# A change to a kernel

A Trainium2 kernel in raw Bass. Each change is traced through the code before it is run; then its result is given, and at the end why.

## The inputs

The reference program's inputs, by name, type and shape:

~~~text
x: float32 [16, 128, 128]
ctx_1024: float32 [16, 128, 128]
L0_xattn_Wq: float32 [128, 128]
L0_xattn_bq: float32 [128]
L0_xattn_Wk: float32 [128, 128]
L0_xattn_bk: float32 [128]
L0_xattn_Wv: float32 [128, 128]
L0_xattn_bv: float32 [128]
L0_xattn_Wo: float32 [128, 128]
L0_xattn_bo: float32 [128]
L0_ffn_Wqkv: float32 [6, 128, 3072]
L0_ffn_q_scale: float32 [6, 64]
L0_ffn_k_scale: float32 [6, 64]
L0_ffn_Wo: float32 [6, 1024, 128]
L0_ffn_ln_g: float32 [6, 128]
L0_ffn_ln_b: float32 [6, 128]
L0_ffn_W1: float32 [6, 128, 682]
L0_ffn_b1: float32 [6, 682]
L0_ffn_W2: float32 [6, 341, 128]
L0_ffn_b2: float32 [6, 128]
L1_xattn_Wq_c: float32 [128, 128]
L1_xattn_bq_c: float32 [128]
L1_xattn_Wk_s: float32 [128, 128]
L1_xattn_bk_s: float32 [128]
L1_xattn_Wv_s: float32 [128, 128]
L1_xattn_bv_s: float32 [128]
L1_xattn_Wq_s: float32 [128, 128]
L1_xattn_bq_s: float32 [128]
L1_xattn_Wk_c: float32 [128, 128]
L1_xattn_bk_c: float32 [128]
L1_xattn_Wv_c: float32 [128, 128]
L1_xattn_bv_c: float32 [128]
L1_xattn_Wg: float32 [128, 256]
L1_xattn_bg: float32 [128]
L1_ffn_wqkv: float32 [2, 128, 1536]
L1_ffn_q_scale: float32 [2, 64]
L1_ffn_k_scale: float32 [2, 64]
L1_ffn_wo: float32 [2, 512, 128]
L1_ffn_ln_g: float32 [2, 128]
L1_ffn_ln_b: float32 [2, 128]
L1_ffn_w1: float32 [2, 128, 682]
L1_ffn_b1: float32 [2, 682]
L1_ffn_w2: float32 [2, 341, 128]
L1_ffn_b2: float32 [2, 128]
~~~

## The kernel

This version passes the check below. Parts that the changes do not touch are left out, as marked.

~~~python
from contextlib import ExitStack
import numpy as np
import concourse.bass as bass
from concourse import mybir
ALU = mybir.AluOpType
ACT = mybir.ActivationFunctionType
F32 = mybir.dt.float32
I32 = mybir.dt.int32
BF16 = mybir.dt.bfloat16
AX = mybir.AxisListType
P = 128
NB = 16
TOK = NB * P
BLK = 512
NBLK = TOK // BLK
HU = 8
DH = 64
XH, XD = 16, 8
HID = int(P * 4 * 2 / 3)
CH = [(0, 128), (128, 128), (256, HID - 256)]
EPS = 1e-5
QK_SCALE = 8.0
MAGIC = float(0x5F3759DF)
MASKED = -1e30
RSQ = 11
UNROLL = 4
PEEL = 6
def rotary_constants(window):
    half = np.arange(0, DH, 2, dtype=np.float32)
    inv_freq = (1.0 / 10000.0 ** (half / DH)).astype(np.float32)
    t = np.arange(P, dtype=np.float32)
    freqs = t[:, None] * inv_freq[None, :]
    base = (half + np.float32(0.4 * DH)) / np.float32(1.4 * DH)
    power = (t - P // 2) / np.float32(window // 2)
    scale = base[None, :] ** power[:, None]
    two = lambda a: np.concatenate([a, a], -1)
    cos, sin, scale = two(np.cos(freqs)), np.sin(freqs), two(scale)
    sin = np.concatenate([-sin, sin], -1)
    return [a.astype(np.float32) for a in (QK_SCALE * cos * scale, QK_SCALE * sin * scale, cos / scale, sin / scale)]
def mask_constant(window):
    i, j = np.arange(P)[:, None], np.arange(P)[None, :]
    return np.where((i < j) | (i > j + window) | (j < (i // window - 1) * window), np.float32(MASKED), np.float32(0))
class Step:
    def __init__(self, units, base, c, r=None):
        self.units, self.base, self.c, self.r = units, base, c, r
    @property
    def parity(self):
        return self.c % 2
    def has(self, lag):
        return self.r is not None or 0 <= self.c - lag < self.units
    def count(self, lag):
        n = self.c + 1 - lag
        if self.r is not None:
            n = self.r * UNROLL + n
        return self.base + n
    def unit(self, lag):
        return self.c - lag if self.r is None else self.r * UNROLL + (self.c - lag)
    def half(self, lag):
        n = self.c - lag
        return (n // 2 if self.r is None else self.r * (UNROLL // 2) + n // 2), n % 2
    def wait(self, eng, sem, lag):
        if self.has(lag):
            eng.wait_ge(sem, self.count(lag))
def run_steps(eng, units, base, last_lag, step, after=None):
    for c in range(PEEL):
        step(Step(units, base, c))
    with eng.Fori(0, (units - PEEL - 2) // UNROLL) as r:
        for c in range(PEEL, PEEL + UNROLL):
            step(Step(units, base, c, r))
    for c in range(units - 2, units + last_lag):
        step(Step(units, base, c))
        if after and c >= units - 1:
            after(c - units)
def build(nc, A, out):
# ... lines 75 to 78 left out
    c_vmask = const("c_vmask", np.tile(np.repeat(np.eye(HU), XD, 1).reshape(1, -1), (P, 1)).astype(np.float32))
    c_head = const("c_head", (np.arange(P)[:, None] // XD == np.arange(XH)[None, :]).astype(np.float32))
    with ExitStack() as ctx:
        sb = lambda name, shape, dt=F32: ctx.enter_context(nc.sbuf_tensor(name, shape, dt))
        sem = lambda name: ctx.enter_context(nc.semaphore(name))
        bank = [ctx.enter_context(nc.psum_tensor(f"bank{i}", [P, BLK], F32)) for i in range(8)]
        bank4 = [b[:].rearrange("p (a n) -> p a n", a=4) for b in bank]
        ident = sb("ident", [P, P])
        ident_b = sb("ident_b", [P, P], BF16)
        mean_w = sb("mean_w", [P, P])
        rot_c = [sb(f"rot_c{n}", [P, 4, DH]) for n in range(2)]
        mask_f = sb("mask_f", [P, 2, P])
        mask_b = sb("mask_b", [P, 2, 4, P], BF16)
        head_m = sb("head_m", [P, XH])
        v_mask = sb("v_mask", [P, HU, HU * XD])
        wqkv = sb("wqkv", [P, 3 * 1024])
        wo = sb("wo", [P, 8, P])
        w1 = sb("w1", [P, 2 * HID])
        w2 = sb("w2", [P, 3, P])
        b1 = sb("b1", [P, 6])
        lnp = sb("lnp", [P, 3])
        qks = sb("qks", [P, 2, DH])
        rot = sb("rot", [P, 4, DH])
        xw = sb("xw", [P, 3, P])
        xwo = sb("xwo", [DH, 2, P])
        xb = sb("xb", [P, 3])
        xbv = sb("xbv", [DH, 2])
        yw_in = sb("yw_in", [P, 8, P])
        yw = sb("yw", [P, 8, P])
        yb = sb("yb", [P, 7])
        base_x = sb("base_x", [P, TOK])
        z = sb("z", [P, TOK])
# ... lines 111 to 116 left out
        x_q, x_k, x_v = (big[:, i * TOK:(i + 1) * TOK] for i in range(3))
        xk_s = [big[:, 3 * TOK + i * HU * P:3 * TOK + (i + 1) * HU * P].rearrange("p (h t) -> p h t", h=HU) for i in range(2)]
        xv_s = [big[:, 4 * TOK + i * HU * DH:4 * TOK + (i + 1) * HU * DH].rearrange("p (h t) -> p h t", h=HU) for i in range(2)]
        gl = [big[:, i * BLK:(i + 1) * BLK] for i in range(2)]
        hid = [big[:, i * BLK:(i + 1) * BLK] for i in range(2, 5)]
        y_qk = big[:, 0:4 * TOK].rearrange("p (a n) -> p a n", a=4)
        y_v = big[:, 4 * TOK:6 * TOK].rearrange("p (b a n) -> p b a n", b=NB, a=2)
        y_ctx = big[:, 6 * TOK:8 * TOK].rearrange("p (a n) -> p a n", a=2)
        hs = [sb(f"hs{i}", [P, P]) for i in range(2)]
        hv = [sb(f"hv{i}", [P, P]) for i in range(2)]
        v_s = [sb(f"v_s{i}", [P, HU, DH]) for i in range(2)]
        sq = [sb(f"sq{i}", [P, HU, DH]) for i in range(2)]
        rc = [[sb(f"rc{i}{j}", [P, HU, DH]) for j in range(2)] for i in range(2)]
        rs = [[sb(f"rs{i}{j}", [P, HU, DH]) for j in range(2)] for i in range(2)]
        ss = sb("ss", [P, 2 * HU])
        ssc = sb("ssc", [P, 2 * HU])
        nt_y = [sb(f"nt_y{i}", [P, 2 * HU]) for i in range(3)]
        nt_a = sb("nt_a", [P, 2 * HU])
        nt_b = sb("nt_b", [P, 2 * HU])
        rnorm = [sb(f"rnorm{i}", [P, 2 * HU]) for i in range(2)]
        q_t = sb("q_t", [P, 4, P])
        k_blk = sb("k_blk", [P, 4, 2, P])
        xq_s = [sb(f"xq_s{i}", [P, P]) for i in range(2)]
        nmx2 = [sb(f"nmx{i}", [P, HU]) for i in range(2)]
        nmx = nmx2[0]
        rsum = sb("rsum", [P, HU])
        rinv = sb("rinv", [P, HU])
        xbq = sb("xbq", [P, 1])
        rstd = sb("rstd", [P, NB])
        lt_s = sb("lt_s", [P, NB])
        lt_y = [sb(f"lt_y{i}", [P, NB]) for i in range(3)]
        lt_a = sb("lt_a", [P, NB])
        lt_b = sb("lt_b", [P, NB])
        prob = [[sb(f"prob{g}", [P, 4, P])[:] for g in range(2)],
                [big[:, 6 * TOK + g * BLK:6 * TOK + (g + 1) * BLK].rearrange("p (h t) -> p h t", h=4) for g in range(2)]]
        prob_t = [sb(f"prob_t{g}", [P, 4, P]) for g in range(2)]
        o_tok = sb("o_tok", [P, HU * DH])
        o_t = sb("o_t", [P, 4, P])
        yq_s = sb("yq_s", [P, 2, 2, P])
        ld_c, ld_x, ld_xw, ld_yw = sem("ld_c"), sem("ld_x"), sem("ld_xw"), sem("ld_yw")
        ld_qkv, ld_rot, ld_wo, ld_ff = sem("ld_qkv"), sem("ld_rot"), sem("ld_wo"), sem("ld_ff")
        c_act, c_pool = sem("c_act"), sem("c_pool")
        in_ps, in_dve, in_act = sem("in_ps"), sem("in_dve"), sem("in_act")
        out_ps, out_dve, out_st = sem("out_ps"), sem("out_dve"), sem("out_st")
        LN = {n: sem("ln_" + n) for n in "mean cen sq var varl bc xn aff".split()}
        ln_rsqrt = sem("ln_rsqrt")
        lnl_rsqrt = sem("lnl_rsqrt")
        FF = {n: sem("ff_" + n) for n in "lo hi sq ag gelu hid y z outer".split()}
        XP = {n: sem("xp_" + n) for n in "q k v qe ke ve bq".split()}
        YP = {n: sem("yp_" + n) for n in "w we qk qke v ve g gd gm sg s mx sh ex rs pt pte o rr on ot ote qs".split()}
        COMMON = "s0 s1 mx0 mx1 ex0 ex1 ri0 ri1 pn0 pn1 pt0 pt1 pe0 pe1 o ote y res".split()
        X0 = {n: sem("x0_" + n) for n in COMMON + "kp qp vp".split()}
        AT = {n: sem("at_" + n) for n in COMMON + "hs hv q k v sqq sqk ve rq rk ssq ssk aq ak mq mk qt kt qte kta ktb rot".split()}
        NT = [sem(f"nt{i}") for i in range(11)]
        NETS = [dict(idx=0, H=16, depth=6, units=32, base0=0, ff0=0, ln0=2, pre="L0_ffn_",
                     Wqkv="Wqkv", Wo="Wo", W1="W1", W2="W2"),
                dict(idx=1, H=8, depth=2, units=16, base0=192, ff0=6, ln0=10, pre="L1_ffn_",
                     Wqkv="wqkv", Wo="wo", W1="w1", W2="w2")]
        def batch_of(net_idx, st, lag):
            return st.half(lag)[0] if net_idx == 0 else st.unit(lag)
        def pe_mean(k, o, src):
            nc.tensor.matmul(bank[o][:], mean_w[:], src[:, k * BLK:(k + 1) * BLK], start=True, stop=True
                             ).then_inc(LN["mean"], 1)
        def pe_var(k, o):
            for b in range(4 * k, 4 * k + 4):
                mm = nc.tensor.matmul(bank[o][:, 2 * b:2 * b + 2], dev[:, b * P:(b + 1) * P], mean_w[:, 0:2],
                                      start=True, stop=True)
            return mm
        def pe_broadcast(k, o):
            for j in range(4):
                b = 4 * k + j
                mm = nc.tensor.transpose(bank4[o][:, j, :], rstd[:, b:b + 1].to_broadcast([P, P]), ident[:])
            mm.then_inc(LN["bc"], 1)
        def ln_pe(pe, m, src, ready):
            for k in range(NBLK):
                ready(pe, k)
                pe_mean(k, k, src)
            for k in range(NBLK):
                pe.wait_ge(LN["sq"], m * 4 + (k + 1))
                mm = pe_var(k, 4)
            mm.then_inc(LN["var"], 1)
            pe.wait_ge(ln_rsqrt, (m + 1) * RSQ)
            for k in range(NBLK):
                pe_broadcast(k, 4 + k)
        def act_square(act, m, k, steps=1):
            b = slice(k * BLK, (k + 1) * BLK)
            act.wait_ge(LN["cen"], m * 4 + (k + 1))
            nc.scalar.activation(dev[:, b], cen[:, b], ACT.Square).then_inc(LN["sq"], steps)
        def ln_act(act, m):
            for k in range(NBLK):
                act_square(act, m, k)
        def dve_centre(dve, m, k, o, src):
            b = slice(k * BLK, (k + 1) * BLK)
            dve.wait_ge(LN["mean"], m * 4 + (k + 1))
            nc.vector.tensor_tensor(cen[:, b], src[:, b], bank[o][:], ALU.subtract).then_inc(LN["cen"], 1)
        def rsqrt(dve, i, before, var_sem, T, o, b0, b1_):
# ... lines 213 to 222 left out
            else:
# ... lines 224 to 227 left out
                elif part == 1:
                    ins = nc.vector.tensor_tensor(lt_b[:, c], lt_a[:, c], lt_s[:, c], ALU.mult)
                else:
                    dst = lt_y[n + 1] if n < 2 else rstd
                    ins = nc.vector.scalar_tensor_tensor(out=dst[:, c], in0=lt_b[:, c], scalar=1.5, in1=y,
                                                         op0=ALU.add, op1=ALU.mult)
            ins.then_inc(T, 1)
        def dve_normalise(dve, m, k, o, dst, affine):
            b = slice(k * BLK, (k + 1) * BLK)
            dve.wait_ge(LN["bc"], m * 4 + (k + 1))
            nc.vector.tensor_tensor(dst[:, b], cen[:, b], bank[o][:], ALU.mult).then_inc(LN["xn"], 1)
            if affine:
                dve.wait_ge(LN["xn"], m * 4 + (k + 1))
                nc.vector.tensor_scalar(dst[:, b], dst[:, b], lnp[:, 0:1], lnp[:, 1:2],
                                        ALU.mult, ALU.add).then_inc(LN["aff"], 1)
        def ln_dve(dve, m, src, dst, affine):
            for k in range(NBLK):
                dve_centre(dve, m, k, k, src)
            for i in range(RSQ):
                rsqrt(dve, i, m, LN["var"], ln_rsqrt, 4, 0, NB)
            for k in range(NBLK):
                dve_normalise(dve, m, k, 4 + k, dst, affine)
        def score_bank(S, p, g):
            return g if S is X0 and p == 0 else 3 + g
        def pe_probs_t(pe, st, S, lc):
            if st.has(lc + 2):
                p = st.half(lc + 2)[1]
                st.wait(pe, S["pn0"], lc + 2)
                if S is AT and st.has(lc):
                    st.wait(pe, S["qte"], lc)
                else:
                    st.wait(pe, S["pe0"], lc + 3)
                for h in range(4):
                    mm = nc.tensor.transpose(bank4[5][:, h, :], prob[p][0][:, h, :], ident[:])
                mm.then_inc(S["pt0"], 1)
                st.wait(pe, S["pn1"], lc + 2)
                if S is AT and st.has(lc):
                    st.wait(pe, S["kta"], lc)
                    st.wait(pe, S["ktb"], lc)
                else:
                    st.wait(pe, S["pe1"], lc + 3)
                for h in range(4):
                    mm = nc.tensor.transpose(bank4[6][:, h, :], prob[p][1][:, h, :], ident[:])
                mm.then_inc(S["pt1"], 1)
        def pe_values(pe, st, S, lc):
            if st.has(lc + 2):
                p = st.half(lc + 2)[1]
                st.wait(pe, S["pe0"], lc + 2)
                if S is AT:
                    st.wait(pe, S["ve"], lc + 2)
                else:
                    st.wait(pe, S["vp"], lc + 2)
                st.wait(pe, S["res"], lc + 3)
                for h in range(HU):
                    if h == 4:
                        st.wait(pe, S["pe1"], lc + 2)
                    pt = prob_t[h // 4][:, h % 4, :]
                    if S is AT:
                        a = DH * (h % 2)
                        mm = nc.tensor.matmul(bank4[7][a:a + DH, h // 2, :], v_s[p][:, h, :], pt, start=True, stop=True)
                    else:
                        mm = nc.tensor.matmul(bank4[7][0:DH, 0, :], xv_s[p][:, h, :], pt,
                                              start=(h == 0), stop=(h == HU - 1))
                mm.then_inc(S["o"], 1)
        def pe_project(pe, st, S, lc, net=0):
            if st.has(lc + 2):
                st.wait(pe, S["ote"], lc + 2)
                p = st.half(lc + 2)[1]
                if S is AT:
                    for j in range(4):
                        mm = nc.tensor.matmul(bank4[7][:, 0, :], wo[:, (4 * p if net == 0 else 0) + j, :],
                                              o_t[:, j, :], start=(j == 0), stop=(j == 3))
                else:
                    mm = nc.tensor.matmul(bank4[7][:, 0, :], xwo[:, p, :], o_t[0:DH, 0, :], start=True, stop=True)
                mm.then_inc(S["y"], 1)
        def act_probs_t(act, st, S, lc):
            if st.has(lc + 2):
                for g in range(2):
                    st.wait(act, S["pt%d" % g], lc + 2)
                    st.wait(act, S["o"], lc + 3)
                    nc.scalar.activation(prob_t[g][:], bank4[5 + g], ACT.Copy).then_inc(S["pe%d" % g], 1)
        def act_outputs(act, st, S, lc):
            if st.has(lc + 2):
                st.wait(act, S["o"], lc + 2)
                st.wait(act, S["y"], lc + 3)
                if S is AT:
                    nc.scalar.activation(o_t[:], bank4[7], ACT.Copy).then_inc(S["ote"], 1)
                else:
                    p = st.half(lc + 2)[1]
                    nc.scalar.activation(o_t[0:DH, 0, :], bank4[7][0:DH, 0, :], ACT.Identity,
                                         bias=xbv[:, p:p + 1]).then_inc(S["ote"], 1)
        def act_exp(act, st, S, lc, g):
            if st.has(lc + 1):
                st.wait(act, S["mx%d" % g], lc + 1)
                p = st.half(lc + 1)[1]
                st.wait(act, S["pt%d" % g], lc + 3)
                st.wait(act, S["ri%d" % g], lc + 2)
                for h in range(4):
                    ins = nc.scalar.activation(prob[p][g][:, h, :], bank4[score_bank(S, p, g)][:, h, :], ACT.Exp,
                                               bias=nmx2[p][:, 4 * g + h:4 * g + h + 1],
                                               accum_out=rsum[:, 4 * g + h:4 * g + h + 1])
                ins.then_inc(S["ex%d" % g], 1)
        def dve_max(dve, st, S, lc, g):
            if st.has(lc):
                st.wait(dve, S["s%d" % g], lc)
                p = st.half(lc)[1]
                nc.vector.tensor_reduce(nmx2[p][:, 4 * g:4 * g + 4], bank4[score_bank(S, p, g)], AX.X, ALU.max, negate=True
                                        ).then_inc(S["mx%d" % g], 1)
        def dve_rinv(dve, st, S, lc, g):
            if st.has(lc + 1):
                st.wait(dve, S["ex%d" % g], lc + 1)
                st.wait(dve, S["pn%d" % g], lc + 2)
                nc.vector.reciprocal(rinv[:, 4 * g:4 * g + 4], rsum[:, 4 * g:4 * g + 4]).then_inc(S["ri%d" % g], 1)
        def pool_divide(pool, st, S, lc, g):
            if st.has(lc + 1):
                st.wait(pool, S["ri%d" % g], lc + 1)
                p = st.half(lc + 1)[1]
                nc.gpsimd.tensor_tensor(prob[p][g], prob[p][g],
                                        rinv[:, 4 * g:4 * g + 4].unsqueeze(2).to_broadcast([P, 4, P]),
                                        ALU.mult).then_inc(S["pn%d" % g], 1)
        def dve_residual(dve, st, S, lc, lag, net=0):
# ... lines 349 to 365 left out
        def _(sp):
            sp.dma_start(cen[:].rearrange("p (b d) -> p b d", b=NB), A["x"].rearrange("b t d -> t b d")).then_inc(ld_x, 16)
            sp.dma_start(dev[:].rearrange("p (b d) -> p b d", b=NB), A["ctx_1024"].rearrange("b t d -> t b d")).then_inc(ld_x, 16)
            sp.dma_start(ident[:], c_ident).then_inc(ld_c, 16)
            for n in range(2):
                sp.dma_start(rot_c[n][:], c_rot[n].rearrange("p (a d) -> p a d", a=4)).then_inc(ld_c, 16)
            sp.dma_start(mask_f[:], c_mask.rearrange("p (a d) -> p a d", a=2)).then_inc(ld_c, 16)
            sp.dma_start(head_m[:], c_head).then_inc(ld_c, 16)
            sp.dma_start(v_mask[:], c_vmask.rearrange("p (h d) -> p h d", h=HU)).then_inc(ld_c, 16)
            col = lambda a: a.rearrange("(p o) -> p o", o=1)
            for i, n in enumerate(("Wq", "Wk", "Wv")):
                sp.dma_start(xw[:, i, :], A["L0_xattn_" + n]).then_inc(ld_xw, 16)
            sp.dma_start(xwo[:], A["L0_xattn_Wo"].rearrange("(a p) n -> p a n", a=2)).then_inc(ld_xw, 16)
            for i, n in enumerate(("bq", "bk", "bo")):
                sp.dma_start(xb[:, i:i + 1], col(A["L0_xattn_" + n])).then_inc(ld_xw, 16)
            for i in range(2):
                sp.dma_start(xbv[:, i:i + 1], col(A["L0_xattn_bv"][i * DH:(i + 1) * DH])).then_inc(ld_xw, 16)
            def load_layer(net, layer, first):
                pre, units = net["pre"], net["units"]
                inner = net["H"] * DH
                n_units = None if first and net["idx"] == 0 else net["base0"] + (0 if first else layer * units)
                n_ff = None if n_units is None else (net["ff0"] + (0 if first else layer)) * 4
                n_rot = None if n_units is None else net["ff0"] + (0 if first else layer)
                if n_units is not None:
                    sp.wait_ge(AT["v"], n_units)
                sp.dma_start(wqkv[:, 0:3 * inner], A[pre + net["Wqkv"]][layer]).then_inc(ld_qkv, 16)
                if n_rot is not None:
                    sp.wait_ge(AT["rot"], n_rot)
                for i, n in enumerate(("q_scale", "k_scale")):
                    sp.dma_start(qks[:, i, :], A[pre + n][layer].rearrange("(o d) -> o d", o=1).to_broadcast([P, DH])
                                 ).then_inc(ld_rot, 16)
                if n_units is not None:
                    sp.wait_ge(AT["y"], n_units)
                sp.dma_start(wo[:, 0:inner // P, :], A[pre + net["Wo"]][layer].rearrange("(j p) n -> p j n", p=P)
                             ).then_inc(ld_wo, 16)
                if n_ff is not None:
                    sp.wait_ge(FF["z"], n_ff)
                ff = [(w1[:], A[pre + net["W1"]][layer])]
                w2_, b1_ = A[pre + net["W2"]][layer], A[pre + "b1"][layer]
                ff.append((w2[:, 0:2, :], w2_[0:256, :].rearrange("(j p) n -> p j n", p=P)))
                ff.append((w2[0:CH[2][1], 2, :], w2_[256:HID, :]))
                for part in range(2):
                    for c, (o, w) in enumerate(CH):
                        ff.append((b1[0:w, 3 * part + c:3 * part + c + 1], col(b1_[part * HID + o:part * HID + o + w])))
                for i, n in enumerate(("ln_g", "ln_b", "b2")):
                    ff.append((lnp[:, i:i + 1], col(A[pre + n][layer])))
                assert len(ff) == 12
                for dst, src in ff:
                    sp.dma_start(dst, src).then_inc(ld_ff, 16)
            net = NETS[0]
            load_layer(net, 0, True)
            names = ["Wq_c", "Wk_s", "Wq_s", "Wk_c", "Wv_s", "Wv_c"]
            for i, n in enumerate(names):
                sp.dma_start(yw_in[:, i, :], A["L1_xattn_" + n]).then_inc(ld_yw, 16)
                sp.dma_start(yb[:, i:i + 1], col(A["L1_xattn_b" + n[1:]])).then_inc(ld_yw, 16)
            sp.dma_start(yw_in[:, 6:8, :], A["L1_xattn_Wg"].rearrange("o (a i) -> o a i", a=2)).then_inc(ld_yw, 16)
            sp.dma_start(yb[:, 6:7], col(A["L1_xattn_bg"])).then_inc(ld_yw, 16)
            with sp.Fori(1, net["depth"]) as layer:
                load_layer(net, layer, False)
            net = NETS[1]
            load_layer(net, 0, True)
            with sp.Fori(1, net["depth"]) as layer:
                load_layer(net, layer, False)
            sp.wait_ge(out_dve, NBLK)
            sp.dma_start(out.rearrange("b t d -> t b d"), cen[:].rearrange("p (b d) -> p b d", b=NB)).then_inc(out_st, 16)
            sp.wait_ge(out_st, 16)
        @block.tensor
        def _(pe):
# ... lines 434 to 460 left out
            def x0_step(st):
                if st.c == 1 and st.r is None:
                    pe.wait_ge(XP["ve"], NBLK)
                    pe.wait_ge(XP["ke"], NBLK)
                pe_probs_t(pe, st, X0, 1)
                if st.has(1):
# ... lines 467 to 469 left out
                    for g in range(2):
                        st.wait(pe, X0["ex%d" % g], 3)
                        nc.tensor.matmul(bank[score_bank(X0, p, g)][:], xq_s[p][:], xk_s[p][:, 4 * g:4 * g + 4, :],
                                         start=True, stop=True).then_inc(X0["s%d" % g], 1)
                pe_values(pe, st, X0, 1)
                pe_project(pe, st, X0, 1)
            run_steps(pe, 32, 0, 3, x0_step)
            def transformer(net):
                ni, units, inner = net["idx"], net["units"], net["H"] * DH
                def steps(base, layer):
                    def step(st):
                        if st.has(2):
                            p = st.half(2)[1]
                            st.wait(pe, AT["mq"], 2)
                            st.wait(pe, AT["pe0"], 5)
                            for j in range(4):
                                mm = nc.tensor.transpose(
                                    bank4[5][:, j, :], rc[0][p][:].rearrange("p h d -> p (h d)")[:, j * P:(j + 1) * P], ident[:])
                            mm.then_inc(AT["qt"], 1)
                            st.wait(pe, AT["mk"], 2)
                            st.wait(pe, AT["pe1"], 5)
                            for j in range(4):
                                mm = nc.tensor.transpose(
                                    bank4[6][:, j, :], rc[1][p][:].rearrange("p h d -> p (h d)")[:, j * P:(j + 1) * P], ident[:])
                            mm.then_inc(AT["kt"], 1)
                        if st.has(0):
                            p = st.parity
                            if st.c == 0 and st.r is None:
                                pe.wait_ge(ld_qkv, (layer + (net["ff0"] + 1)) * 16)
                            st.wait(pe, AT["hs"], 0)
                            o = 512 * p if ni == 0 else 0
                            st.wait(pe, AT["sqq"], 1)
                            nc.tensor.matmul(bank[0][:], hs[p][:], wqkv[:, o:o + 512], start=True, stop=True).then_inc(AT["q"], 1)
                            st.wait(pe, AT["sqk"], 1)
                            nc.tensor.matmul(bank[1][:], hs[p][:], wqkv[:, inner + o:inner + o + 512], start=True, stop=True).then_inc(AT["k"], 1)
                        pe_probs_t(pe, st, AT, 2)
                        if st.has(3):
                            p = st.half(3)[1]
                            o = 2 * inner + (512 * p if ni == 0 else 0)
                            st.wait(pe, AT["hv"], 3)
                            st.wait(pe, AT["ve"], 4)
                            nc.tensor.matmul(bank[2][:], hv[p][:], wqkv[:, o:o + 512], start=True, stop=True).then_inc(AT["v"], 1)
                        pe_values(pe, st, AT, 2)
                        if st.has(2):
                            st.wait(pe, AT["qte"], 2)
                            st.wait(pe, AT["kta"], 2)
                            st.wait(pe, AT["ktb"], 2)
                            for g in range(2):
                                st.wait(pe, AT["ex%d" % g], 3)
                                for j in range(2):
                                    pair = bank[3 + g][:, 256 * j:256 * j + 256]
                                    nc.tensor.matmul(pair, ident_b[:], mask_b[:, ni, 2 * j:2 * j + 2], start=True, stop=False)
                                    mm = nc.tensor.matmul(pair, q_t[:, 2 * g + j, :], k_blk[:, 2 * g + j], start=False, stop=True)
                                mm.then_inc(AT["s%d" % g], 1)
                        if st.c == 4 and st.r is None:
                            pe.wait_ge(ld_wo, (layer + (net["ff0"] + 1)) * 16)
                        pe_project(pe, st, AT, 2, ni)
                    f, m = layer + net["ff0"], layer + net["ln0"]
                    def after(n):
                        if n == 0:
                            for k in range(3):
                                pe.wait_ge(FF["lo"], f * 4 + (k + 1))
                                pe.wait_ge(FF["hi"], f * 4 + (k + 1))
                                if k == 2:
                                    pe.wait_ge(LN["cen"], m * 4 + 1)
                                pe_mean(k, k % 2, shifted_f)
                        if n == 1:
                            for k in range(3):
                                pe.wait_ge(FF["sq"], f * 3 + max(2, k + 1))
                                mm = pe_var(k, 1)
                            mm.then_inc(LN["var"], 1)
                        if n == 2:
                            pe.wait_ge(ln_rsqrt, (m + 1) * RSQ)
                            for k in range(3):
                                if k == 2:
                                    pe.wait_ge(LN["xn"], m * 4 + 1)
                                pe_broadcast(k, k % 2)
                    run_steps(pe, units, base, 4, step, after)
                def feed_forward(layer):
                    f, m = layer + net["ff0"], layer + net["ln0"]
                    pe.wait_ge(ld_ff, (f + 1) * 192)
                    def down(i):
                        k, c = divmod(i, 3)
                        w = CH[c][1]
                        pe.wait_ge(FF["hid"], f * 12 + (i + 1))
                        mm = nc.tensor.matmul(bank[4 + k][:], w2[0:w, c, :], hid[i % 3][0:w, :], start=(c == 0), stop=(c == 2))
                        if c == 2:
                            mm.then_inc(FF["y"], 1)
                    for i in range(3 * NBLK):
# ... lines 559 to 565 left out
                        nc.tensor.matmul(bank[2 + i % 2][0:w, :], w1[:, HID + o:HID + o + w], x, start=True, stop=True)
                        nc.tensor.matmul(bank[i % 2][0:w, :], w1[:, o:o + w], x, start=True, stop=True).then_inc(FF["ag"], 1)
                        if i >= 2:
                            down(i - 2)
# ... lines 570 to 606 left out
            for b2 in range(NB // 2):
                if b2 >= 2:
                    pe.wait_ge(YP["ve"], b2 - 1)
                for j in range(2):
                    b = 2 * b2 + j
# ... lines 612 to 615 left out
            pe.wait_ge(YP["qke"], 16)
            pe.wait_ge(YP["ve"], 8)
            def y_scores(it):
                pe.wait_ge(YP["qs"], it + 1)
                for j in range(2):
                    for a in range(2):
                        ks = y_qk[:, 2 * a + 1, :].rearrange("p (b t) -> p b t", b=NB)[:, it * 2 + j, :]
                        mm = nc.tensor.matmul(bank4[3][:, 2 * j + a, :], yq_s[:, j, a, :], ks, start=True, stop=True)
                mm.then_inc(YP["s"], 1)
            def y_rest(it, scores_next):
                cnt = it + 1
                pe.wait_ge(YP["ex"], cnt)
                for i in range(4):
                    mm = nc.tensor.transpose(bank4[4][:, i, :], prob[0][0][:, i, :], ident[:])
                mm.then_inc(YP["pt"], 1)
                if scores_next:
                    y_scores(it + 1)
# ... lines 633 to 660 left out
        def _(act):
            act.wait_ge(ld_c, 96)
            nc.scalar.activation(ident_b[:], ident[:], ACT.Copy).then_inc(c_act, 1)
            for n in range(2):
                nc.scalar.activation(mask_b[:, n], mask_f[:, n, :].unsqueeze(1).to_broadcast([P, 4, P]), ACT.Copy
                                     ).then_inc(c_act, 1)
            for k in range(NBLK):
                act.wait_ge(in_ps, NBLK + k + 1)
                nc.scalar.activation(ctx_t[:, k * BLK:(k + 1) * BLK], bank[4 + k][:], ACT.Copy).then_inc(in_act, 1)
            ln_act(act, 0)
            act.wait_ge(ld_xw, 9 * 16)
# ... lines 672 to 676 left out
            for k in range(NBLK):
                act.wait_ge(XP["v"], k + 1)
                nc.scalar.activation(x_v[:, k * BLK:(k + 1) * BLK], bank[k][:], ACT.Copy).then_inc(XP["ve"], 1)
            def x0_step(st):
                act_exp(act, st, X0, 1, 0)
                act_probs_t(act, st, X0, 1)
                act_exp(act, st, X0, 1, 1)
                act_outputs(act, st, X0, 1)
            run_steps(act, 32, 0, 3, x0_step)
            def transformer(net):
                ni, units = net["idx"], net["units"]
                def step(st):
                    act_exp(act, st, AT, 2, 0)
                    if st.has(2):
                        st.wait(act, AT["qt"], 2)
                        st.wait(act, AT["s1"], 3)
                        nc.scalar.activation(q_t[:], bank4[5], ACT.Copy).then_inc(AT["qte"], 1)
                        st.wait(act, AT["kt"], 2)
                        nc.scalar.activation(k_blk[0:DH, :, 0, :], bank4[6][0:DH], ACT.Copy).then_inc(AT["kta"], 1)
                        nc.scalar.activation(k_blk[DH:P, :, 1, :], bank4[6][DH:P], ACT.Copy).then_inc(AT["ktb"], 1)
                    act_probs_t(act, st, AT, 2)
                    if st.has(0):
                        st.wait(act, AT["rq"], 0)
                        st.wait(act, AT["ssq"], 1)
                        nc.scalar.activation(sq[0][:].rearrange("p h d -> p (h d)"), bank[0][:], ACT.Square).then_inc(AT["sqq"], 1)
                        st.wait(act, AT["rk"], 0)
                        st.wait(act, AT["ssk"], 1)
                        nc.scalar.activation(sq[1][:].rearrange("p h d -> p (h d)"), bank[1][:], ACT.Square).then_inc(AT["sqk"], 1)
                    act_exp(act, st, AT, 2, 1)
                    act_outputs(act, st, AT, 2)
                    if st.has(3):
                        st.wait(act, AT["v"], 3)
                        st.wait(act, AT["o"], 5)
                        nc.scalar.activation(v_s[st.half(3)[1]][:].rearrange("p h d -> p (h d)"), bank[2][:],
                                             ACT.Copy).then_inc(AT["ve"], 1)
                ln_act(act, net["ln0"] - 1)
                with act.Fori(0, net["depth"]) as layer:
                    f, m = layer + net["ff0"], layer + net["ln0"]
                    base = layer * units + net["base0"]
                    zb = z[:].rearrange("p (b t) -> p b t", b=NB)
                    def shift_up(k):
                        nc.scalar.activation(shifted[DH:P, 4 * k:4 * k + 4, 1:P], zb[DH:P, 4 * k:4 * k + 4, 0:P - 1],
                                             ACT.Copy).then_inc(FF["hi"], 1)
                    def after(n):
                        if n == -1:
                            act.wait_ge(AT["res"], base + 3 * units // 4)
                            for k in range(3):
                                shift_up(k)
# ... lines 725 to 740 left out
            for g in range(2):
                act.wait_ge(YP["w"], g + 1)
                nc.scalar.activation(yw[:, 4 * g:4 * g + 4, :], bank4[g], ACT.Copy).then_inc(YP["we"], 1)
            for n in range(16):
                act.wait_ge(YP["qk"], n + 1)
                nc.scalar.activation(y_qk[:, n // 4, (n % 4) * BLK:(n % 4 + 1) * BLK], bank[2 + n % 6][:], ACT.Identity,
                                     bias=yb[:, n // 4:n // 4 + 1]).then_inc(YP["qke"], 1)
            for b2 in range(NB // 2):
                act.wait_ge(YP["v"], b2 + 1)
                nc.scalar.activation(y_v[:, 2 * b2:2 * b2 + 2].rearrange("p b a n -> p (b a) n"), bank4[b2 % 2], ACT.Copy
                                     ).then_inc(YP["ve"], 1)
            with act.Fori(0, NB // 2) as it:
                cnt = it + 1
                act.wait_ge(YP["sh"], cnt)
                nc.scalar.activation(prob[0][0], prob[0][0], ACT.Exp, scale=float(1 / np.sqrt(P))).then_inc(YP["ex"], 1)
                act.wait_ge(YP["pt"], cnt)
                nc.scalar.activation(prob_t[0][:], bank4[4], ACT.Copy).then_inc(YP["pte"], 1)
                act.wait_ge(YP["ot"], cnt)
                src = bank4[6].rearrange("p (j a) n -> p j a n", j=2)
                for a in range(2):
                    dst = y_ctx[:, a, :].rearrange("p (i n) -> p i n", i=NB // 2)[:, it, :].rearrange("p (j n) -> p j n", j=2)
                    nc.scalar.activation(dst, src[:, :, a, :], ACT.Identity, bias=yb[:, 4 + a:5 + a]).then_inc(YP["ote"], 1)
            for k in range(NBLK):
                act.wait_ge(YP["g"], k + 1)
                nc.scalar.activation(dev[:, k * BLK:(k + 1) * BLK], bank[k][:], ACT.Sigmoid, bias=yb[:, 6:7]
                                     ).then_inc(YP["sg"], 1)
            transformer(NETS[1])
        @block.gpsimd
        def _(pool):
            nc.gpsimd.memset(mean_w[:], 1.0 / P).then_inc(c_pool, 1)
            for i in range(2):
                nc.gpsimd.memset(hs[i][:], 0.0)
                nc.gpsimd.memset(hv[i][:], 0.0)
            nc.gpsimd.memset(k_blk[:], 0.0)
            nc.gpsimd.memset(shifted[:], 0.0)
            pool.wait_ge(ld_c, 96)
            pool.wait_ge(XP["qe"], NBLK)
            pool.wait_ge(XP["ve"], NBLK)
            def x0_step(st):
                if st.has(0):
                    st.wait(pool, X0["s1"], 2)
                if st.has(2):
                    st.wait(pool, X0["o"], 4)
                pool_divide(pool, st, X0, 1, 0)
                if st.has(0):
                    b, p = st.half(0)
                    nc.gpsimd.tensor_copy(xq_s[p][:], x_q.rearrange("p (b t) -> p b t", b=NB)[:, b, :]
                                          ).then_inc(X0["qp"], 1)
                if st.has(2):
                    b, p = st.half(2)
                    nc.gpsimd.tensor_tensor(
                        xv_s[p], x_v.rearrange("p (b t) -> p b t", b=NB)[:, b, DH * p:DH * p + DH].unsqueeze(1)
                        .to_broadcast([P, HU, DH]), v_mask[:], ALU.mult).then_inc(X0["vp"], 1)
                pool_divide(pool, st, X0, 1, 1)
            run_steps(pool, 32, 0, 3, x0_step)
            def transformer(net):
                ni, units = net["idx"], net["units"]
                def step(st):
                    if st.has(1):
                        p = st.half(1)[1]
                        st.wait(pool, NT[10], 1)
                        for i, (a, m) in enumerate((("aq", "mq"), ("ak", "mk"))):
                            st.wait(pool, AT[a], 1)
                            nc.gpsimd.tensor_tensor(rc[i][p][:], rc[i][p][:],
                                                    rnorm[p][:, HU * i:HU * i + HU].unsqueeze(2).to_broadcast([P, HU, DH]),
                                                    ALU.mult).then_inc(AT[m], 1)
                    pool_divide(pool, st, AT, 2, 0)
                    if st.has(0):
                        p = st.parity
                        for i, (r_, a) in enumerate((("rq", "aq"), ("rk", "ak"))):
                            st.wait(pool, AT[r_], 0)
                            nc.gpsimd.tensor_tensor(rc[i][p][:], rc[i][p][:], rs[i][p][:], ALU.add).then_inc(AT[a], 1)
                    pool_divide(pool, st, AT, 2, 1)
                with pool.Fori(0, net["depth"]) as layer:
                    m = layer + net["ln0"]
                    def after(n):
                        if n == 0:
                            for k in range(3):
                                b = slice(k * BLK, (k + 1) * BLK)
                                pool.wait_ge(LN["cen"], m * 4 + (k + 1))
                                nc.gpsimd.tensor_tensor(dev[:, b], cen[:, b], cen[:, b], ALU.mult).then_inc(FF["sq"], 1)
                    run_steps(pool, units, layer * units + net["base0"], 4, step, after)
            transformer(NETS[0])
# ... lines 824 to 832 left out
        def _(dve):
# ... lines 834 to 861 left out
            def newton(st, i):
# ... lines 863 to 866 left out
                if i == 0:
                    st.wait(dve, AT["ssq"], 0)
                    st.wait(dve, AT["ssk"], 0)
                    ins = nc.vector.tensor_scalar(ssc[:], ss[:], 1e-24, None, ALU.max)
                elif i == 1:
                    ins = nc.vector.tensor_scalar(nt_y[0][:].bitcast(I32), ssc[:].bitcast(I32), -0.5, MAGIC, ALU.mult, ALU.add)
                else:
# ... lines 874 to 881 left out
                    else:
                        if n == 2:
                            st.wait(dve, AT["mk"], 2)
                        ins = nc.vector.scalar_tensor_tensor(out=dst[:], in0=nt_b[:], scalar=1.5, in1=y[:],
                                                             op0=ALU.add, op1=ALU.mult)
                ins.then_inc(NT[i], 1)
            def rotate(st, i):
                if not st.has(0):
                    return
                p = st.parity
                st.wait(dve, AT["q" if i == 0 else "k"], 0)
                st.wait(dve, AT["qt" if i == 0 else "kt"], 2)
                src = bank[i][:].rearrange("p (h d) -> p h d", h=HU)
                nc.vector.tensor_tensor(rc[i][p][:], src, rot[:, 2 * i, :].unsqueeze(1).to_broadcast([P, HU, DH]), ALU.mult)
                hd = DH // 2
                for a in range(2):
                    dst = rs[i][p][:, :, a * hd:(a + 1) * hd]
                    ins = nc.vector.tensor_tensor(dst, src[:, :, (1 - a) * hd:(2 - a) * hd],
                                                  rot[:, 2 * i + 1, a * hd:(a + 1) * hd].unsqueeze(1).to_broadcast([P, HU, hd]),
                                                  ALU.mult)
                ins.then_inc(AT["rq" if i == 0 else "rk"], 1)
            def sum_squares(st, i):
                if st.has(0):
                    st.wait(dve, AT["sqq" if i == 0 else "sqk"], 0)
                    nc.vector.tensor_reduce(ss[:, HU * i:HU * i + HU], sq[i][:], AX.X, ALU.add
                                            ).then_inc(AT["ssq" if i == 0 else "ssk"], 1)
            def transformer(net):
                ni, units = net["idx"], net["units"]
                zb = z[:].rearrange("p (b t) -> p b t", b=NB)
                def shift(st, lag, dst, sem_, free, free_lag):
                    if not st.has(lag):
                        return
                    b = batch_of(ni, st, lag)
                    p = (st.c - lag) % 2
                    st.wait(dve, free, free_lag)
                    nc.vector.tensor_scalar(dst[p][0:DH, :], zb[0:DH, b, :], 1.0, None, ALU.mult)
                    nc.vector.tensor_scalar(dst[p][DH:P, 1:P], zb[DH:P, b, 0:P - 1], 1.0, None, ALU.mult
                                            ).then_inc(sem_, 1)
# ... lines 920 to 945 left out
                with dve.Fori(0, net["depth"]) as layer:
# ... lines 947 to 950 left out
                    for i in range(2):
                        nc.vector.tensor_tensor(rot[:, 2 * i, :], rot_c[ni][:, 2 * i, :], qks[:, i, :], ALU.mult)
                        hd = DH // 2
                        for a in range(2):
                            ins = nc.vector.tensor_tensor(rot[:, 2 * i + 1, a * hd:(a + 1) * hd],
                                                          rot_c[ni][:, 2 * i + 1, a * hd:(a + 1) * hd],
                                                          qks[:, i, (1 - a) * hd:(2 - a) * hd], ALU.mult)
                    ins.then_inc(AT["rot"], 1)
                    dve.wait_ge(AT["rot"], f + 1)
                    m = layer + net["ln0"]
                    def shift_low(k):
                        nc.vector.tensor_copy(shifted[0:DH, 4 * k:4 * k + 4, :],
                                              z[:].rearrange("p (b t) -> p b t", b=NB)[0:DH, 4 * k:4 * k + 4, :]
                                              ).then_inc(FF["lo"], 1)
                    def after(n):
                        if n == -1:
                            dve.wait_ge(AT["res"], base + 3 * units // 4)
                            for k in range(3):
                                shift_low(k)
                        if n == 0:
                            for k in range(3):
                                dve.wait_ge(FF["lo"], f * 4 + (k + 1))
                                dve_centre(dve, m, k, k % 2, shifted_f)
                        if n == 1:
                            for i in range(RSQ):
                                rsqrt(dve, i, m, LN["var"], ln_rsqrt, 1, 0, 12)
                        if n == 2:
                            dve.wait_ge(ld_ff, (f + 1) * 192)
                            for k in range(3):
                                dve_normalise(dve, m, k, k % 2, cen, True)
# ... lines 981 to 985 left out
                    def close(k):
                        b = slice(k * BLK, (k + 1) * BLK)
                        dve.wait_ge(FF["y"], f * 4 + (k + 1))
                        nc.vector.scalar_tensor_tensor(out=z[:, b], in0=bank[4 + k][:], scalar=lnp[:, 2:3], in1=z[:, b],
                                                       op0=ALU.add, op1=ALU.add).then_inc(FF["z"], 1)
# ... lines 991 to 1048 left out
_INS = ["x", "ctx_1024"] + ["L0_xattn_" + n for n in "Wq bq Wk bk Wv bv Wo bo".split()] \
# ... lines 1050 to 1052 left out
def kernel(**inputs):
# ... lines 1054 to 1057 left out
    for name in _INS:
        a = np.ascontiguousarray(inputs[name])
        arrays[f"in_{name}_dram"] = a
        aps[name] = nc.dram_tensor(f"in_{name}_dram", a.shape, mybir.dt.from_np(a.dtype), kind="ExternalInput").ap()
    out = nc.dram_tensor("out_0_dram", (NB, P, P), F32, kind="ExternalOutput").ap()
# ... lines 1063 to 1066 left out
~~~

## The check

Each version is built for the chip and then run in the instruction-level simulator with its race detector on. The run must end, and the outputs must be finite and agree with the reference within bounds. A version can fail by a data race, a semaphore race, a deadlock, NaN or inf, wrong values, a read of memory that it has not written, or a refusal by the build. The simulator fills memory that was never written with NaN and refuses most reads of bytes that still belong to an earlier tile.

## Change 1, to the kernel above

~~~diff
--- before.py
+++ after.py
@@ -92,7 +92,7 @@
         head_m = sb("head_m", [P, XH])
         v_mask = sb("v_mask", [P, HU, HU * XD])
         wqkv = sb("wqkv", [P, 3 * 1024])
-        wo = sb("wo", [P, 8, P])
+        wo = sb("wo", [P, 2, 4, P])
         w1 = sb("w1", [P, 2 * HID])
         w2 = sb("w2", [P, 3, P])
         b1 = sb("b1", [P, 6])
@@ -135,7 +135,7 @@
         nt_b = sb("nt_b", [P, 2 * HU])
         rnorm = [sb(f"rnorm{i}", [P, 2 * HU]) for i in range(2)]
         q_t = sb("q_t", [P, 4, P])
-        k_blk = sb("k_blk", [P, 4, 2, P])
+        k_t = sb("k_t", [P, 4, P])
         xq_s = [sb(f"xq_s{i}", [P, P]) for i in range(2)]
         nmx2 = [sb(f"nmx{i}", [P, HU]) for i in range(2)]
         nmx = nmx2[0]
@@ -166,7 +166,7 @@
         YP = {n: sem("yp_" + n) for n in "w we qk qke v ve g gd gm sg s mx sh ex rs pt pte o rr on ot ote qs".split()}
         COMMON = "s0 s1 mx0 mx1 ex0 ex1 ri0 ri1 pn0 pn1 pt0 pt1 pe0 pe1 o ote y res".split()
         X0 = {n: sem("x0_" + n) for n in COMMON + "kp qp vp".split()}
-        AT = {n: sem("at_" + n) for n in COMMON + "hs hv q k v sqq sqk ve rq rk ssq ssk aq ak mq mk qt kt qte kta ktb rot".split()}
+        AT = {n: sem("at_" + n) for n in COMMON + "hs hv q k v sqq sqk ve rq rk ssq ssk aq ak mq mk qt kt qte kte rot".split()}
         NT = [sem(f"nt{i}") for i in range(11)]
         NETS = [dict(idx=0, H=16, depth=6, units=32, base0=0, ff0=0, ln0=2, pre="L0_ffn_",
                      Wqkv="Wqkv", Wo="Wo", W1="W1", W2="W2"),
@@ -262,8 +262,7 @@
                 mm.then_inc(S["pt0"], 1)
                 st.wait(pe, S["pn1"], lc + 2)
                 if S is AT and st.has(lc):
-                    st.wait(pe, S["kta"], lc)
-                    st.wait(pe, S["ktb"], lc)
+                    st.wait(pe, S["kte"], lc)
                 else:
                     st.wait(pe, S["pe1"], lc + 3)
                 for h in range(4):
@@ -278,16 +277,16 @@
                 else:
                     st.wait(pe, S["vp"], lc + 2)
                 st.wait(pe, S["res"], lc + 3)
-                for h in range(HU):
-                    if h == 4:
+                for i in range(HU):
+                    if i == 4:
                         st.wait(pe, S["pe1"], lc + 2)
-                    pt = prob_t[h // 4][:, h % 4, :]
+                    pt = prob_t[i // 4][:, i % 4, :]
                     if S is AT:
-                        a = DH * (h % 2)
-                        mm = nc.tensor.matmul(bank4[7][a:a + DH, h // 2, :], v_s[p][:, h, :], pt, start=True, stop=True)
+                        h, a = 2 * (i % 4) + i // 4, DH * (i % 2)
+                        mm = nc.tensor.matmul(bank4[7][a:a + DH, i // 2, :], v_s[p][:, h, :], pt, start=True, stop=True)
                     else:
-                        mm = nc.tensor.matmul(bank4[7][0:DH, 0, :], xv_s[p][:, h, :], pt,
-                                              start=(h == 0), stop=(h == HU - 1))
+                        mm = nc.tensor.matmul(bank4[7][0:DH, 0, :], xv_s[p][:, i, :], pt,
+                                              start=(i == 0), stop=(i == HU - 1))
                 mm.then_inc(S["o"], 1)
         def pe_project(pe, st, S, lc, net=0):
             if st.has(lc + 2):
@@ -295,7 +294,7 @@
                 p = st.half(lc + 2)[1]
                 if S is AT:
                     for j in range(4):
-                        mm = nc.tensor.matmul(bank4[7][:, 0, :], wo[:, (4 * p if net == 0 else 0) + j, :],
+                        mm = nc.tensor.matmul(bank4[7][:, 0, :], wo[:, j // 2, (2 * p if net == 0 else 0) + j % 2, :],
                                               o_t[:, j, :], start=(j == 0), stop=(j == 3))
                 else:
                     mm = nc.tensor.matmul(bank4[7][:, 0, :], xwo[:, p, :], o_t[0:DH, 0, :], start=True, stop=True)
@@ -396,8 +395,10 @@
                                  ).then_inc(ld_rot, 16)
                 if n_units is not None:
                     sp.wait_ge(AT["y"], n_units)
-                sp.dma_start(wo[:, 0:inner // P, :], A[pre + net["Wo"]][layer].rearrange("(j p) n -> p j n", p=P)
-                             ).then_inc(ld_wo, 16)
+                wo_ = A[pre + net["Wo"]][layer].rearrange("(j a g d) n -> a g d j n", a=2, g=2, d=DH)
+                for a in range(2):
+                    for g in range(2):
+                        sp.dma_start(wo[DH * a:DH * a + DH, g, 0:inner // 256, :], wo_[a, g]).then_inc(ld_wo, 16)
                 if n_ff is not None:
                     sp.wait_ge(FF["z"], n_ff)
                 ff = [(w1[:], A[pre + net["W1"]][layer])]
@@ -512,17 +513,19 @@
                         pe_values(pe, st, AT, 2)
                         if st.has(2):
                             st.wait(pe, AT["qte"], 2)
-                            st.wait(pe, AT["kta"], 2)
-                            st.wait(pe, AT["ktb"], 2)
+                            st.wait(pe, AT["kte"], 2)
                             for g in range(2):
                                 st.wait(pe, AT["ex%d" % g], 3)
-                                for j in range(2):
-                                    pair = bank[3 + g][:, 256 * j:256 * j + 256]
-                                    nc.tensor.matmul(pair, ident_b[:], mask_b[:, ni, 2 * j:2 * j + 2], start=True, stop=False)
-                                    mm = nc.tensor.matmul(pair, q_t[:, 2 * g + j, :], k_blk[:, 2 * g + j], start=False, stop=True)
-                                mm.then_inc(AT["s%d" % g], 1)
+                                nc.tensor.matmul(bank[3 + g][:], ident_b[:], mask_b[:, ni], start=True, stop=False)
+                            for h in range(HU):
+                                g = h % 2
+                                rows = slice(DH * g, DH * g + DH)
+                                mm = nc.tensor.matmul(bank4[3 + g][:, h // 2, :], q_t[rows, h // 2, :], k_t[rows, h // 2, :],
+                                                      start=False, stop=h >= 6)
+                                if h >= 6:
+                                    mm.then_inc(AT["s%d" % g], 1)
                         if st.c == 4 and st.r is None:
-                            pe.wait_ge(ld_wo, (layer + (net["ff0"] + 1)) * 16)
+                            pe.wait_ge(ld_wo, (layer + (net["ff0"] + 1)) * 64)
                         pe_project(pe, st, AT, 2, ni)
                     f, m = layer + net["ff0"], layer + net["ln0"]
                     def after(n):
@@ -692,8 +695,7 @@
                         st.wait(act, AT["s1"], 3)
                         nc.scalar.activation(q_t[:], bank4[5], ACT.Copy).then_inc(AT["qte"], 1)
                         st.wait(act, AT["kt"], 2)
-                        nc.scalar.activation(k_blk[0:DH, :, 0, :], bank4[6][0:DH], ACT.Copy).then_inc(AT["kta"], 1)
-                        nc.scalar.activation(k_blk[DH:P, :, 1, :], bank4[6][DH:P], ACT.Copy).then_inc(AT["ktb"], 1)
+                        nc.scalar.activation(k_t[:], bank4[6], ACT.Copy).then_inc(AT["kte"], 1)
                     act_probs_t(act, st, AT, 2)
                     if st.has(0):
                         st.wait(act, AT["rq"], 0)
@@ -771,7 +773,6 @@
             for i in range(2):
                 nc.gpsimd.memset(hs[i][:], 0.0)
                 nc.gpsimd.memset(hv[i][:], 0.0)
-            nc.gpsimd.memset(k_blk[:], 0.0)
             nc.gpsimd.memset(shifted[:], 0.0)
             pool.wait_ge(ld_c, 96)
             pool.wait_ge(XP["qe"], NBLK)
~~~

### Trace

1. The hunks in order.
- `wo` becomes `[P, 2, 4, P]`, with the same bytes as before.
- `k_blk` `[P,4,2,P]` becomes `k_t` `[P,4,P]`.
- Semaphores `kta` and `ktb` become `kte`.
- `pe_probs_t` waits on `kte` before writing bank 6.
- `pe_values` loops over a position i, with head `2*(i%4)+i//4` for AT, into bank 7.
- `pe_project` indexes `wo[:, j//2, 2p+j%2]`.
- The load of `wo` becomes four DMAs, each adding 16 to `ld_wo`.
- The scores in banks 3 and 4 become one 512-column mask matmul each, then eight 64-row matmuls; the `ld_wo` wait is scaled by 64.
- ACT makes one copy of bank 6 into `k_t`.
- The `k_blk` memset goes.

2. Which head lands where in the scores? `g = h % 2`, destination `bank4[3 + g][:, h // 2, :]`. The transposes of `rc` place heads 2j and 2j+1 at partitions 0..63 and 64..127 of slot j. For h=0, rows 0..63 of slot 0 go to bank 3 slot 0. For h=5, rows 64..127 of slot 2 go to bank 4 slot 2. For h=7, rows 64..127 of slot 3 go to bank 4 slot 3. Each contraction covers one head only, so the zero blocks of `k_blk` have no remaining purpose. `act_exp`, `dve_max`, `dve_rinv` and `pool_divide` all index by `(g, slot)` alike, so their statistics stay with their scores.

3. Does the accumulation survive? The mask matmul reads `mask_b[:, ni]`, 4*128 = 512 columns, which is one full 2 KiB bank. Its `start=True` clears the bits, overwrites and sets bits on all columns. Each head then writes 128 disjoint columns with `start=False`, so it adds to the mask once. No second `start=True` touches the bank in between. For h=0..5 `stop` is False, and no matmul into slots 0..2 carries a stop. The Trainium skill's PSUM page says the last flag behaves as 0x0, so the data are unaffected. The final matmul of each bank does carry `stop=True`.

4. Can different row tiles collide in one bank? Even heads use rows 0..63 and write bank 3 only. Odd heads use rows 64..127 and write bank 4 only. h=0 and h=1 may overlap in the array, but in different banks. The mask matmul uses all 128 rows and thus shares row groups with each following tile, so it is not a disjoint row tile. Operands `q_t[rows]` and `k_t[rows]` both start at 0 or both at 64, and outputs start at partition 0. These are legal tile positions. Both operands are float32 as before.

5. Completion signals. h=6 increments `s0` and h=7 increments `s1`. The Trainium skill's tensor engine page says matmuls complete in program order even across row tiles, so `s0` covers h=0,2,4,6 and `s1` covers all eight. ACT rewrites `q_t` and then `k_t` after `st.wait(act, AT["s1"], 3)`, which, where `has(3)` is true, covers every earlier read of both. `dve_max` reads bank 3 after `s0` while h=7 may still write bank 4, a different bank.

6. Reuse of banks 3 and 4. Before the masks, PE waits for `ex0` and `ex1` at lag 3. `ex` waits on `mx`, so both readers of each bank are finished. At c=2 `has(3)` is false and nothing older exists. At c=3 the count is base+1, which is unit 0. In the last scoring step, c = units+1, the count is base+units-1.

7. `s0` now comes after the `ex1` wait; can that close a cycle? At step c, `ex1` for unit c-3 comes after ACT's `rq` and `rk` waits for unit c. It also needs `mx1` for c-3, whose scores PE issued in step c-1, `pt1` for c-5, and `ri1` for c-4. The PE producers of q and k for unit c stand earlier in PE's step. A cycle would need DVE to take the first max of unit c-2 ahead of its rotate of unit c. The order inside the DVE `step` is left out. PE already waited for this `ex1` before `s1` and before `pe_project`; only `s0` moves later. The printed lines show no cycle, but this remains an open exposure.

8. Bank 6 and `kte`. PE increments `kt`; ACT copies all 128 partitions of bank 6 to `k_t` and increments `kte` once per unit. `pe_probs_t` and the scores both wait for `kte` at lag 2. At c=2 that value is base+1. Every printed `kta` and `ktb` use has been replaced. `k_t` is fully written before its first read, so the lost memset leaves no NaN. Its removal takes away no increment.

9. `pe_values` by hand. i=0: head 0, slot 0 low. i=1: head 2, slot 0 high. i=2: head 4, slot 1 low. i=3: head 6, slot 1 high. i=4: head 1, slot 2 low. i=5: head 3. i=6: head 5. i=7: head 7, slot 3 high. `prob_t[i//4][:, i%4]` holds head `2*(i%4)+i//4`, matching `v_s`. The `pe1` wait at i=4 precedes the first read of `prob_t[1]`. The X0 branch keeps its order with i in the place of h, and its start at 0 and stop at 7.

10. `wo` by hand. Row order `(j a g d)` means head = 4J+2a+g, stored at partitions 64a.., index [g, J]. Projection j=0 with p=0 reads g=0, J=0: heads 0 and 2, equal to slot 0. j=1 reads J=1: heads 4 and 6. j=2 reads g=1, J=0: heads 1 and 3. j=3 reads heads 5 and 7. With p=1, J=2,3 gives heads 8..15. Net 1 has `inner // 256` = 2, and only J=0,1 are read. Each DMA has shape [64, J, 128] on both sides, with the partition in dim 0.

11. `ld_wo` counts. One layer gives 4*16 = 64. The first wait is 64, the last layer of net 0 (layer=5) 384, and net 1 (ff0=6) 448 and 512. Could later DMAs fill the count early? The next load follows `sp.wait_ge(AT["y"], n_units)`, reached only after PE passed the earlier wait and made all projections. Only complete sets of four meet each wait, and the same wait protects the old weights from being overwritten.

12. Weighing. Space shrinks, head order agrees from scores to `Wo`, and all new counts match. The riskiest new access is the pair of adjacent 64-row matmuls in different row tiles; `bank4[3 + g]` with `g = h % 2` keeps them in separate banks. What remains is the unseen DVE order behind the delayed `s0`, and the treatment of the partial stops. The forecast is a pass.

Verdict before the run: it passes the check (chance of passing: 86 in 100).

### Result

The version passed the check. It also gave the right result on a Trainium2 chip.

## Why change 1 passed

A near version failed with a data race:

~~~text
PsumBankConflict: PSUM bank conflict (core 0): PE WRITE(bank4) and the earlier PE WRITE(bank4) both use PSUM bank 4, partitions 0-31, and nothing orders them: the earlier instruction is PE instruction #756 and engine PE is only synchronized with PE instructions through #748. PSUM collision: two Tensor Engine matmuls from different row tiles (stationary operands at SBUF partitions 64 and 0, tiling mode 64x128) write the same PSUM bank quadrant (partitions 0-127 and 0-127) without ordering. The PE array runs different row tiles of one tiling mode concurrently; on trn2 this is NRT error 1004 (PSUM_COLLISION) at 4 or more fp32 columns per matmul and silently wrong sums at 1-2 columns.
[cut]
~~~

From that version to this one (the hunks that bear on the fault; one other is left out):

~~~diff
--- before.py
+++ after.py
@@ -269,5 +269,4 @@
                     mm = nc.tensor.transpose(bank4[6][:, h, :], prob[p][1][:, h, :], ident[:])
                 mm.then_inc(S["pt1"], 1)
-        GROUPS = [(0, 5, 2, 7), (1, 4, 3, 6)]
         def pe_values(pe, st, S, lc):
             if st.has(lc + 2):
@@ -283,12 +282,10 @@
                         st.wait(pe, S["pe1"], lc + 2)
                     pt = prob_t[i // 4][:, i % 4, :]
-                    h = i
                     if S is AT:
-                        h = GROUPS[i // 4][i % 4]
-                        a = DH * (h % 2)
-                        mm = nc.tensor.matmul(bank4[7][a:a + DH, h // 2, :], v_s[p][:, h, :], pt, start=True, stop=True)
+                        h, a = 2 * (i % 4) + i // 4, DH * (i % 2)
+                        mm = nc.tensor.matmul(bank4[7][a:a + DH, i // 2, :], v_s[p][:, h, :], pt, start=True, stop=True)
                     else:
-                        mm = nc.tensor.matmul(bank4[7][0:DH, 0, :], xv_s[p][:, h, :], pt,
-                                              start=(h == 0), stop=(h == HU - 1))
+                        mm = nc.tensor.matmul(bank4[7][0:DH, 0, :], xv_s[p][:, i, :], pt,
+                                              start=(i == 0), stop=(i == HU - 1))
                 mm.then_inc(S["o"], 1)
         def pe_project(pe, st, S, lc, net=0):
@@ -298,5 +295,5 @@
                 if S is AT:
                     for j in range(4):
-                        mm = nc.tensor.matmul(bank4[7][:, 0, :], wo[:, (4 * p if net == 0 else 0) + j, :],
+                        mm = nc.tensor.matmul(bank4[7][:, 0, :], wo[:, j // 2, (2 * p if net == 0 else 0) + j % 2, :],
                                               o_t[:, j, :], start=(j == 0), stop=(j == 3))
                 else:
@@ -399,6 +396,8 @@
                 if n_units is not None:
                     sp.wait_ge(AT["y"], n_units)
-                sp.dma_start(wo[:, 0:inner // P, :], A[pre + net["Wo"]][layer].rearrange("(j p) n -> p j n", p=P)
-                             ).then_inc(ld_wo, 16)
+                wo_ = A[pre + net["Wo"]][layer].rearrange("(j a g d) n -> a g d j n", a=2, g=2, d=DH)
+                for a in range(2):
+                    for g in range(2):
+                        sp.dma_start(wo[DH * a:DH * a + DH, g, 0:inner // 256, :], wo_[a, g]).then_inc(ld_wo, 16)
                 if n_ff is not None:
                     sp.wait_ge(FF["z"], n_ff)
@@ -520,12 +519,12 @@
                                 nc.tensor.matmul(bank[3 + g][:], ident_b[:], mask_b[:, ni], start=True, stop=False)
                             for h in range(HU):
-                                g = 0 if h in GROUPS[0] else 1
-                                i, rows = GROUPS[g].index(h), slice(DH * (h % 2), DH * (h % 2) + DH)
-                                mm = nc.tensor.matmul(bank4[3 + g][:, i, :], q_t[rows, h // 2, :], k_t[rows, h // 2, :],
+                                g = h % 2
+                                rows = slice(DH * g, DH * g + DH)
+                                mm = nc.tensor.matmul(bank4[3 + g][:, h // 2, :], q_t[rows, h // 2, :], k_t[rows, h // 2, :],
                                                       start=False, stop=h >= 6)
                                 if h >= 6:
                                     mm.then_inc(AT["s%d" % g], 1)
                         if st.c == 4 and st.r is None:
-                            pe.wait_ge(ld_wo, (layer + (net["ff0"] + 1)) * 16)
+                            pe.wait_ge(ld_wo, (layer + (net["ff0"] + 1)) * 64)
                         pe_project(pe, st, AT, 2, ni)
                     f, m = layer + net["ff0"], layer + net["ln0"]
~~~

The split scores could most easily break where 64-row matmuls of different row tiles meet in one PSUM bank. `g = h % 2` serves as both the row tile, `slice(DH * g, DH * g + DH)`, and the bank, `bank4[3 + g]`. Of the eight head matmuls, those into bank 3 therefore use only rows 0..63 and those into bank 4 only rows 64..127; the mask matmuls use all 128 rows.

The near version took the bank from `GROUPS = [(0, 5, 2, 7), (1, 4, 3, 6)]` but the rows from `h % 2`, mixing row tiles in both banks. Its message names bank 4 and stationary partitions 64 and 0. The pair is likely h=3 then h=4, adjacent in issue and both in `GROUPS[1]`. The deciding rule is in the message and in the Trainium skill's PSUM page: different row tiles may not write one bank quadrant at once. In-order completion of matmuls does not lift it.

The parity grouping makes slots of `o_t` hold heads (0,2), (4,6), (1,3), (5,7). The rearranged load of `wo` with `wo[:, j // 2, ... + j % 2, :]` matches that order, and four DMAs per layer match the factor 64.

The trace in hindsight. The forecast was right. Step 4 decided it, naming the row tiles and their banks; steps 9 and 10 closed the head order. Step 6 is false in "nothing older exists": banks 3 and 4 carry earlier X0 scores and, in later layers, the outputs of `bank[2 + i % 2]` and `bank[4 + k]` in `feed_forward`. `has(3)` at c=2 only shows that no unit of this pass is older; ordering against those uses rests partly on left-out lines. Step 7 rested on the left-out DVE `step`. The pass settles its deadlock doubt and, with the correct chip result, the partial-stop doubt of step 12.

To carry over. When full-row matmuls are split into 64-row tiles, list each matmul's row tile and PSUM bank and check that no two row tiles write one bank quadrant unordered. If heads are regrouped for this, follow the new order into the output weights.
